# A change to a kernel

A Trainium2 kernel in raw Bass. Each change is traced through the code before it is run; then its result is given, and at the end why.

## The inputs

From the reference program:

~~~python
kernel_name = 'mk_lm_tower_d1_tok_ids768_r4_b79e98'
~~~

The reference program's inputs, by name, type and shape:

~~~text
x: int32 [2, 1024]
L0_tok_link_ids: int32 [8]
L0_tok_wte: float32 [50257, 192]
L0_tok_gamma: float32 [192]
L0_tok_beta: float32 [192]
L0_tok_W_proj: float32 [512, 192]
L0_tok_W_val: float32 [512, 192]
L0_tok_W_out: float32 [192, 512]
L0_tok_value_traces: float32 [8, 64, 64]
L0_attn_W_qkv: float32 [192, 576]
L0_attn_b_qkv: float32 [576]
L0_attn_W_proj: float32 [192, 192]
L0_attn_b_proj: float32 [192]
L0_attn_W_gp: float32 [192, 49]
L0_attn_alpha: float32 []
L0_ffn_phi: float32 [64, 16, 192]
L0_ffn_ln_g: float32 [64, 192]
L0_ffn_ln_b: float32 [64, 192]
L0_ffn_w1: float32 [64, 192, 384]
L0_ffn_b1: float32 [64, 384]
L0_ffn_w2: float32 [64, 384, 192]
L0_ffn_b2: float32 [64, 192]
~~~

## The kernel

This version passes the check below. Parts that the changes do not touch are left out, as marked.

~~~python
from contextlib import ExitStack
import concourse.bass as bass
from concourse import mybir
F32 = mybir.dt.float32
F32R = mybir.dt.float32r
I32 = mybir.dt.int32
ALU = mybir.AluOpType
ACT = mybir.ActivationFunctionType
AX = mybir.AxisListType.X
P = 128
def build(nc, a, out):
    NB, S = a["x"].shape
    D = a["L0_tok_wte"].shape[1]
# ... lines 14 to 19 left out
    DB = D - P
    Q = 64
    KT = S // P
    NT = NB * KT
# ... lines 24 to 29 left out
    NS = NE * NP
    ST = NS // P
    PAIRS = ST // 2
# ... lines 33 to 38 left out
    SCALE = float(D) ** -0.5
# ... lines 40 to 42 left out
    def sb(name, shape, dt=F32, where=None, side="left"):
        return (where or ctx).enter_context(nc.sbuf_tensor(name, shape, dt, side=side))
    def sem(name):
        return ctx.enter_context(nc.semaphore(name))
    with ctx:
        ident = sb("ident", [P, P])
# ... lines 49 to 57 left out
        mhalf = sb("mhalf", [P, 32])
# ... lines 59 to 64 left out
        rsC = sb("rsC", [P, NT])
        riC = sb("riC", [P, NT])
        nmC = sb("nmC", [P, NT])
        mxC = sb("mxC", [P, NT])
        zero = sb("zero", [P, 1])
        csq = sb("csq", [P, NB, ST])
# ... lines 71 to 76 stand in the diff
            X1L.append(sb(f"X1L{b}", [P, 2, S], F32R, where))
        def queries(b, where):
            for names, tile in ((qAh, "qAh"), (qAl, "qAl"), (qB, "qB"), (gD, "gD"), (gL, "gL"), (gP, "gP")):
                names.append(sb(f"{tile}{b}", [P, S], F32R, where))
        attn0, front0, tops = ExitStack(), ExitStack(), ExitStack()
        keys(0, attn0)
        XH = sb("XH", [P, 2, NB * SLOTS * Q], F32R, front0)
# ... lines 84 to 90 left out
        top = sb("top", [P, NS], where=tops)
        ctop = sb("ctop", [P, NS], where=tops)
# ... lines 93 to 96 left out
        XL = sb("XL", [P, 2, NB * SLOTS * Q], F32R, front1)
# ... lines 98 to 104 left out
        xs = sb("xs", [P, ST, 2 * P])
# ... lines 106 to 108 left out
        xsT = sb("xsT", [P, 2, NE, NB, NP])
# ... lines 110 to 125 left out
        idx = sb("idx", [P, NB * (KT + 1)], I32, front)
# ... lines 127 to 135 left out
        tok = sb("tok", [P, NB * (KT + 1), D], where=front)
# ... lines 137 to 169 left out
        uP = sb("uP", [P, NB, D], F32R, late)
# ... lines 171 to 197 left out
        AREA = 2 * S + S + KT * P + NB * D + KT * NS + 3 * NS + KT * XN + 8 * P
# ... lines 199 to 205 left out
        ys = sb("ys", [P, YR, NB, D])
        used = PB * P + 2 * HID + 2 * HC * P + YB * D + YR * NB * D
# ... lines 208 to 215 left out
        def bank(k, n=1):
            return ps[:, k:k + n, :].rearrange("p k c -> p (k c)")
        names = """ids_side ids_moved in_ids in_tok in_mix in_attn in_phi barrier v_chain a_chain p_chain x1l_zeroed   idx_ready
              mask_ready   cnt_ready wpt_ready setup_filled setup_taken
            ones_ready half_ready front_stats front_rstd xh_ready xT_filled xh_copied xl_ready q_filled q_squared
            q_normed q_fac qe_ready gram_done cprime_done cc_ready xm_ready update_done r1_ready traces_done
            tt_ready mix_done mm_ready xl_ones wn_ready h_filled h_stats h_rstd h_taken x1_ready x1T_filled
            x1h_ready x1l_ready pr_filled pr_taken g_gelu g_shifted g_exp gw_ready gwT_filled gwT_hi gwT_taken
            u_filled u_taken qp_filled qph_taken qpl_taken alpha_exp s_filled gw_filled s_copied z_ready e_ready
# ... lines 225 to 231 stand in the diff
        ys_stored = [sem(f"ys_stored{i}") for i in range(YB)]
        ys_loaded = [sem(f"ys_loaded{i}") for i in range(YR)]
        w1_loaded = [sem(f"w1_loaded{r}") for r in range(RING)]
        w2_loaded = [sem(f"w2_loaded{r}") for r in range(RING)]
        def loaded(g):
# ... lines 237 to 243 left out
        INNER = KT - 3
        PER_PASS = 2
        FIRST_PASS = KT + 1
        ON_POOL = [(0, 2), (0, 3), (0, 6), (0, 7), (1, 6), (1, 7)]
        ON_DVE = [(b, k) for b in range(NB) for k in range(KT) if (b, k) not in ON_POOL]
        def logit_bank(i):
            return 2 * (i % 2) if i < KT else 0
        def x2T_bank(i):
# ... lines 252 to 257 stand in the diff
            return lsr[:, k % 4 if b else k, :]
        def ls_free(eng, b, k):
            if b:
                eng.wait_ge(m["dispatched"], k + 1)
        def shifted(eng, b, k):
            if (b, k) in ON_POOL:
                eng.wait_ge(m["d_shifted"], ON_POOL.index((b, k)) + 1)
            else:
                eng.wait_ge(m["d_shifted_v"], ON_DVE.index((b, k)) + 1)
        def half_of(blk):
            b, hf = divmod(blk, S // 512)
            return b, slice(hf * 512, (hf + 1) * 512)
        def x2(i):
            return x2a[:, i, :] if i < KT else x2b[:, i - KT, :]
        def pass_tiles(s):
            if FIRST_PASS <= s < FIRST_PASS + KT // PER_PASS:
                return [PER_PASS * (s - FIRST_PASS) + k for k in range(PER_PASS)]
# ... lines 275 to 286 left out
        def store_half(eng, jj):
            o4 = out.rearrange("b (q k j) d -> b q j k d", k=KT, j=2)
            for i in range(0, NT, 4):
                b, k = divmod(i, KT)
                eng.wait_ge(m["yp_taken"], NT * (ST - 1) + i + 4)
                eng.dma_start(o4[b, :, jj, k:k + 4, :], res[jj * Q:(jj + 1) * Q, i:i + 4, :]).then_inc(m["stored"], 16)
        @block.sync
        def _(sp):
# ... lines 295 to 298 left out
            sp.dma_start(ident[:], a["c_ident"]).then_inc(m["in_ids"], 16)
            sp.dma_start(links[:], a["L0_tok_link_ids"].unsqueeze(0).broadcast_to([P, NL])).then_inc(m["in_tok"], 16)
            sp.dma_start(valid[:], a["c_valid"]).then_inc(m["in_tok"], 16)
            sp.dma_start(gam[:], a["L0_tok_gamma"].unsqueeze(0).broadcast_to([P, D])).then_inc(m["in_tok"], 16)
            sp.dma_start(bet[:], a["L0_tok_beta"].unsqueeze(0).broadcast_to([P, D])).then_inc(m["in_tok"], 16)
# ... lines 304 to 312 left out
            sp.dma_start(bproj[:], a["L0_attn_b_proj"].unsqueeze(0).broadcast_to([P, D])).then_inc(m["in_attn"], 16)
            sp.dma_start(aw[:, 0:1], a["L0_attn_alpha"].broadcast_to([P, 1])).then_inc(m["in_attn"], 16)
# ... lines 315 to 335 left out
            sp.wait_ge(m["pair_done"], PAIRS)
# ... lines 337 to 342 left out
            for g in range(NG - RING):
                sp.wait_ge(m["hid_filled"], g + 1)
# ... lines 345 to 350 left out
        def _(pool):
            pc = [0]
            def link(ins):
                pc[0] += 1
                ins.then_inc(m["p_chain"], 1)
                pool.wait_ge(m["p_chain"], pc[0])
            nc.gpsimd.memset(ones[:], 1.0).then_inc(m["ones_ready"], 1)
            link(nc.gpsimd.memset(mhalf[:], -0.5))
            nc.gpsimd.memset(XL[DB:P, 1, :].bitcast(F32), 1.0).then_inc(m["xl_ones"], 1)
            pool.wait_ge(m["idx_ready"], 1)
            def front_factors(b):
                t = slice(b * KT, (b + 1) * KT)
                pool.wait_ge(m["front_stats"], (b + 1) * KT)
                link(nc.gpsimd.tensor_scalar(ve[:, t], mv[:, t, 1], 1e-5, None, ALU.add))
                link(nc.gpsimd.tensor_tensor(rstd[:, t], ve[:, t], mhalf[:, 0:KT], ALU.pow))
                link(nc.gpsimd.tensor_tensor(nmr[:, t], mv[:, t, 0], rstd[:, t], ALU.mult))
                nc.gpsimd.tensor_scalar(nmr[:, t], nmr[:, t], -1.0, None, ALU.mult).then_inc(m["front_rstd"], 1)
            for i in range(NB * (KT + 1)):
# ... lines 369 to 371 left out
                nc.gpsimd.indirect_dma_start(
                    tok[:, i, :], None, a["L0_tok_wte"], bass.IndirectOffsetOnAxis(ap=idx[:, i:i + 1], axis=0)
                ).then_inc(gathered[i], 16)
            front_factors(1)
            pool.wait_ge(m["front_rstd"], NB)
            for b in range(NB):
                nc.gpsimd.memset(X1L[b][DB:P, 1, :].bitcast(F32), 1.0).then_inc(m["xl_ones"], 1)
            pool.wait_ge(m["xl_ones"], 1 + NB)
            def rsqrt(i, eps):
                link(nc.gpsimd.tensor_scalar(ve[:, i:i + 1], mv[:, i, 1:2], eps, None, ALU.add))
                return nc.gpsimd.tensor_tensor(rstd[:, i:i + 1], ve[:, i:i + 1], mhalf[:, 0:1], ALU.pow)
            def head_factors(i):
                pool.wait_ge(m["q_normed"], i + 1)
                link(nc.gpsimd.tensor_scalar(fac[:, i, :], ss[:, i, :], 1e-16, None, ALU.max))
                link(nc.gpsimd.tensor_tensor(fac[:, i, :], fac[:, i, :], mhalf[:, 0:HEADS], ALU.pow))
                nc.gpsimd.tensor_scalar(fac[:, i, :], fac[:, i, :], mask[:, i:i + 1], None, ALU.mult).then_inc(m["q_fac"], 1)
# ... lines 388 to 390 left out
            def ln_factors(i, eps, done):
                link(rsqrt(i, eps))
                nc.gpsimd.tensor_scalar(nmr[:, i:i + 1], mv[:, i, 0:1], rstd[:, i:i + 1], -1.0,
                                        ALU.mult, ALU.mult).then_inc(done, 1)
# ... lines 395 to 400 left out
            for b in range(NB):
                nc.gpsimd.memset(X1L[b][DB:P, 1, :].bitcast(F32), 0.0).then_inc(m["x1l_zeroed"], 1)
            pool.wait_ge(m["x1l_zeroed"], NB)
            link(nc.gpsimd.memset(x2a[:, :, 0:1], 1.0))
            nc.gpsimd.memset(X2L[DB:P, :, 1, :].bitcast(F32), 0.0).then_inc(m["ones_written"], 1)
            pool.wait_ge(m["ones_written"], 1)
            pool.wait_ge(m["ph_summed"], 1)
            link(nc.gpsimd.tensor_scalar(prs[:], pss[:], 1e-6, None, ALU.add))
            nc.gpsimd.tensor_tensor(prs[:].rearrange("p c k -> p (c k)"), prs[:].rearrange("p c k -> p (c k)"),
                                    mhalf[:, 0:2 * NP], ALU.pow).then_inc(m["ph_rsqrt"], 1)
# ... lines 411 to 434 stand in the diff
                        if n < 4:
# ... lines 436 to 442 stand in the diff
                shift(*x)
            for j in range(PAIRS):
                xs_factors(1, j)
            meet(pool, 2)
            def choose(g):
                if g >= PB:
                    pool.wait_ge(m["y_filled"], g - PB + 1)
                nc.gpsimd.tensor_copy(pick[:, g % PB, :].rearrange("p (e r) -> p e r", e=GE),
                                      sel[:, GE * g:GE * (g + 1)].bitcast(F32).unsqueeze(2).broadcast_to([P, GE, NB * NP])
# ... lines 452 to 454 left out
            for g in range(NG):
# ... lines 456 to 461 left out
                rows = slice((g % 2) * GE * NP, (g % 2 + 1) * GE * NP)
                y4 = ys_dram[g].rearrange("(j b s) d -> b j s d", b=NB, s=NP)
                for b in range(NB):
                    nc.gpsimd.dma_start(ys[rows, t % YR, b, :], y4[b]).then_inc(ys_loaded[t % YR], 16)
        @block.tensor
        def _(pe):
# ... lines 468 to 477 left out
            def permute(dst, src, n):
                for b in range(NB):
                    for jj in range(2):
                        last = mm(dst[jj * Q:(jj + 1) * Q, b * n:(b + 1) * n], ident[:, b * Q:(b + 1) * Q],
# ... lines 482 to 498 left out
            for name, lo, n in (("wpA", 0, P), ("wpB1", CB1, P), ("wpB2", CB2, DB + 2)):
                d = fill(name)
                for t in range(HP):
                    last = nc.tensor.transpose(d[0:n, t * P:(t + 1) * P], wpt[:, t, lo:lo + n], ident[:])
                filled(last)
            def prepare(name):
                if name in ("wqT", "wkT", "wvT3"):
# ... lines 506 to 508 left out
                    for c, (lo, n) in enumerate(((0, P), (P, DB))):
                        cols = slice(y * D + lo, y * D + lo + n)
                        nc.tensor.transpose(d[0:n, c * D:c * D + P], wqkA[:, cols], ident[:])
                        last = nc.tensor.transpose(d[0:n, c * D + P:(c + 1) * D], wqkB[:, cols], ident[0:DB, 0:DB])
# ... lines 513 to 523 left out
                elif name in ("tvA", "tvB"):
# ... lines 525 to 527 left out
                    for t in range(HP):
                        last = nc.tensor.transpose(d[0:n, t * P:(t + 1) * P], wv[:, t, lo:lo + n], ident[:])
                elif name in ("toA", "toB"):
                    n, rows = {"toA": (P, woA), "toB": (DB, woB)}[name]
                    d = fill(name)
                    for t in range(HP):
                        last = nc.tensor.transpose(d[:, t * n:(t + 1) * n], rows[:, t * P:(t + 1) * P], ident[0:n, 0:n])
# ... lines 535 to 541 left out
            def slots(b, s):
                lo = (b * SLOTS + s) * Q
                return slice(lo, lo + P)
            gram = bank(4)[:, 0:HP * DT].rearrange("p (t c) -> p t c", t=HP)
            cpr = bank(5)
            def tok_T(i):
# ... lines 548 to 551 left out
                nc.tensor.transpose(d[:, 0:P], xh[:, i % 3, 0:P], ident[:])
                nc.tensor.transpose(d[:, P:2 * P], xh[:, i % 3, P:P + 2 * DB], ident[:]).then_inc(m["xT_filled"], 1)
# ... lines 554 to 621 left out
            pe.wait_ge(m["wn_ready"], NB)
# ... lines 623 to 630 left out
            def x1_T(i):
# ... lines 632 to 636 left out
                nc.tensor.transpose(d[:, P:2 * P], x1t[:, i % 3, P:P + 2 * DB], ident[:]).then_inc(m["x1T_filled"], 1)
# ... lines 638 to 645 left out
            pe.wait_ge(m["xl_ones"], 1 + NB)
# ... lines 647 to 655 left out
            for blk in range(NT * P // 512):
                for c0, w in ((0, slice(0, P)), (1, slice(P, P + 2 * DB))):
# ... lines 658 to 668 left out
            for j in range(NT // 4):
                for q in range(4):
                    last = nc.tensor.transpose(bank(j)[:, q * P:(q + 1) * P], gw[:, 4 * j + q, :], ident[:])
                last.then_inc(m["gwT_filled"], 1)
            def phi_T(j):
# ... lines 674 to 677 left out
                for q in range(8):
                    last = nc.tensor.transpose(d[:, q * NE:(q + 1) * NE], phn[:, 8 * p8 + q, half * P:(half + 1) * P],
                                               ident[0:NE, 0:NE])
                last.then_inc(m["ph_filled"], 1)
            def beside_scores():
                for j in range(4):
                    phi_T(j)
                for b in range(NB):
# ... lines 686 to 693 left out
            pe.wait_ge(m["x1l_zeroed"], NB)
            def scores(i, held):
                b, k = divmod(i, KT)
                n = slice(k * P, (k + 1) * P)
                if i >= 1:
                    pe.wait_ge(m["s_copied"], i)
                if held:
                    pe.wait_ge(m["l_copied"], held[0] + 1)
                for hf in range(2):
                    d = bank(hf)
                    c = slice(hf * 512, (hf + 1) * 512)
# ... lines 705 to 712 left out
                if held:
                    pe.wait_ge(m["l_copied"], held[1] + 1)
                for hf in range(2):
                    d = bank(2 + hf)
                    c = slice(hf * 512, (hf + 1) * 512)
# ... lines 718 to 720 left out
            def turn(i):
# ... lines 722 to 725 left out
                else:
                    pe.wait_ge(m["ph_copied"], 4)
                    pe.wait_ge(m["u_taken"], NB)
                if i >= KT:
                    pe.wait_ge(m["x2l_ready"], min(KT, PER_PASS * (i - KT + 1)))
                for k in range(KT):
                    last = nc.tensor.transpose(bank(4 + k // 4)[:, (k % 4) * P:(k % 4 + 1) * P],
                                               zz[:, i % 2, k * P:(k + 1) * P], ident[:])
                    if k % 4 == 3:
                        last.then_inc(m["et_filled"], 1)
            def attend(i):
                b, k = divmod(i, KT)
                n = slice(k * P, (k + 1) * P)
# ... lines 739 to 750 left out
            def x2_T(i):
                pe.wait_ge(m["x2_ready"], i + 1)
                if 2 <= i < KT or i >= KT + 2:
                    pe.wait_ge(m["x2l_ready"], i - 1)
# ... lines 755 to 757 left out
                nc.tensor.transpose(d[:, 0:P], x2(i)[:, 1:1 + P], ident[:])
                nc.tensor.transpose(d[:, P:2 * P], x2(i)[:, 1 + P:1 + P + 2 * DB], ident[:]).then_inc(m["x2T_filled"], 1)
            def logits(i):
                pe.wait_ge(m["x2l_ready"], i + 1)
                if i == 0:
                    pe.wait_ge(m["ph_ready"], 1)
                if i < KT:
                    s = FIRST_PASS + i // PER_PASS
                    pe.wait_ge(m["z_ready"] if i % 2 else m["s_copied"], s + 1)
                elif i > KT:
                    pe.wait_ge(m["l_copied"], i)
                for hf in range(2):
                    d = bank(logit_bank(i) + hf)
                    c = slice(hf * 512, (hf + 1) * 512)
# ... lines 772 to 775 left out
                    mm(d, xHt[:, 1, :], phB[:, c], start=False, stop=False)
                    last = mm(d, xLt[:, 1, :], phB[:, c], start=False, stop=True)
                last.then_inc(m["l_filled"], 1)
            def dispatch(b, k, pairs):
                i = b * KT + k
# ... lines 781 to 787 stand in the diff
                for j in pairs:
                    for t in (2 * j, 2 * j + 1):
                        d = acc_bank(b, j)[:, (t % 2) * 256:(t % 2) * 256 + 1 + D]
# ... lines 791 to 796 stand in the diff
                    pe.wait_ge(m["xsT_ready"], j + 1)
                for half in range(2):
                    for t in (2 * j, 2 * j + 1):
                        last = nc.tensor.transpose(bank(4 + j)[:, half * 256 + (t % 2) * P:half * 256 + (t % 2 + 1) * P],
                                                   xs[:, t, half * P:(half + 1) * P], ident[:])
                last.then_inc(m["xsT_filled"], 1)
            for s in range(NT + 1):
# ... lines 804 to 814 left out
                if s == FIRST_PASS - 1:
# ... lines 816 to 822 left out
            for i in range(KT, NT):
# ... lines 824 to 826 left out
                k, half = divmod(i - KT, 2)
                last = dispatch(0, k, (2 * half, 2 * half + 1))
                if half:
                    last.then_inc(m["dispatched"], 1)
            for j in range(PAIRS):
# ... lines 832 to 841 stand in the diff
                    last = dispatch(1, k, (j,))
                last.then_inc(m["pair_done"], 1)
                if j >= 2:
                    xs_T(1, j - 2)
            xs_T(1, PAIRS - 2)
            xs_T(1, PAIRS - 1)
            meet(pe, 2)
            def hidden_bias(g):
                if g >= 1:
                    pe.wait_ge(m["hid_gelu"], g)
                pe.wait_ge(m["pick_ready"], g + 1)
                mm(bank(0)[:, 0:HID], pick[:, g % PB, :], bhl[:, 0:HID], start=True, stop=False, skip_group_check=True)
            def hidden(g):
# ... lines 855 to 862 left out
                last.then_inc(m["hid_filled"], 1)
            def hidden_T(g):
                pe.wait_ge(m["hid_gelu"], g + 1)
                if g >= 1:
                    pe.wait_ge(m["hT_ready"], g)
                for c in range(HC):
                    last = nc.tensor.transpose(bank(1)[:, c * P:(c + 1) * P], hs[:, g % 2, c:HID:HC], ident[:])
                last.then_inc(m["hT_filled"], 1)
# ... lines 871 to 874 left out
            def expert_out(g):
                r = g % RING
                pe.wait_ge(w2_loaded[r], loaded(g))
                pe.wait_ge(m["hT_ready"], g + 1)
# ... lines 879 to 883 left out
                last.then_inc(m["y_filled"], 1)
            def combine_T(u):
                t, b = divmod(u, NB)
                if u >= 1:
                    pe.wait_ge(m["cT_copied"], u)
                for k in range(KT):
                    last = nc.tensor.transpose(bank(3 + k // 4)[:, (k % 4) * P:(k % 4 + 1) * P],
                                               ec(b * KT + k)[:, t * P:(t + 1) * P], ident[:])
                last.then_inc(m["cT_filled"], 1)
            def combine(u):
                t, b = divmod(u, NB)
                pe.wait_ge(m["cT_copied"], u + 1)
                pe.wait_ge(ys_loaded[t % YR], 16 * 2 * NB * (t // YR + 1))
# ... lines 897 to 921 left out
        def _(act):
            sc = nc.scalar
            ac = [0]
            def link(ins):
                ac[0] += 1
                ins.then_inc(m["a_chain"], 1)
                act.wait_ge(m["a_chain"], ac[0])
            def normalise(i):
# ... lines 930 to 936 left out
                sc.activation(xh[:, i % 3, 0:D], tok[:, t, :], ACT.Identity, bias=nmr[:, i:i + 1], scale=rstd[:, i:i + 1])
                sc.activation(xh[:, i % 3, D:D + DB], tok[:, t, P:D], ACT.Identity, bias=nmr[:, i:i + 1],
                              scale=rstd[:, i:i + 1]).then_inc(m["xh_ready"], 1)
            def masked(i):
# ... lines 941 to 944 left out
                sc.activation(xm[:, i % 3, 0:D], xh[:, i % 3, 0:D], ACT.Copy, scale=mask[:, i:i + 1])
                sc.copy(xm[:, i % 3, D:D + 1], mask[:, i:i + 1]).then_inc(m["xm_ready"], 1)
            def hi_parts(i):
# ... lines 948 to 950 left out
                sc.copy(XH[:, :, lo:lo + P], bank(i % 2)[:, 0:2 * P].rearrange("p (h c) -> p h c", h=2)
                        ).then_inc(m["xh_copied"], 1)
            def squares(i):
# ... lines 954 to 956 left out
                sc.activation(sq[:, i % 2, :], q_bank(i), ACT.Square).then_inc(m["q_squared"], 1)
# ... lines 958 to 966 left out
            for t in range(0, HP, 2):
                last = sc.copy(mm_[:, t, :], bank(t // 2)[:, 0:D])
            last.then_inc(m["mm_ready"], 1)
            for s in range(NT + 6):
                if 4 <= s < NT + 4:
                    i = s - 4
                    act.wait_ge(m["x1T_filled"], i + 1)
                    sc.copy(X1H[i // KT][:, :, (i % KT) * P:(i % KT + 1) * P], bank(3 + i % 2)[:, 0:2 * P].rearrange("p (h c) -> p h c", h=2)
                            ).then_inc(m["x1h_ready"], 1)
                if 2 <= s < NT + 2:
# ... lines 977 to 981 left out
                    sc.activation(x1t[:, i % 3, 0:D], d[:, 0:D], ACT.Identity, bias=nmr[:, i:i + 1], scale=rstd[:, i:i + 1])
                    sc.activation(x1t[:, i % 3, D:D + DB], d[:, P:D], ACT.Identity, bias=nmr[:, i:i + 1],
                                  scale=rstd[:, i:i + 1]).then_inc(m["x1_ready"], 1)
                if s >= 6:
                    i = s - 6
                    act.wait_ge(m["pr_filled"], i + 1)
                    sc.copy(pr[:, i, :], bank(5 + i % 2)[:, 0:W2N]).then_inc(m["pr_taken"], 1)
            meet(act, 1)
            logit = pr[:, :, D:D + G]
            sc.activation(logit, logit, ACT.Gelu).then_inc(m["g_gelu"], 1)
            for j in range(2 * (NT * P // 512)):
# ... lines 993 to 995 left out
                sc.copy((qB if c0 else qAh)[b][:, n], bank(4 + j % 4)).then_inc(m["qph_taken"], 1)
                if j == 1:
                    act.wait_ge(m["g_shifted"], 1)
                    sc.activation(logit, logit, ACT.Exp).then_inc(m["g_exp"], 1)
                    sc.activation(aw[:, 1:2], aw[:, 0:1], ACT.Exp, scale=-1.0).then_inc(m["alpha_exp"], 1)
            for j in range(NT // 4):
                act.wait_ge(m["gwT_filled"], j + 1)
                b, c = half_of(j)
                sc.copy(gP[b][0:DB, c], bank(j)[0:DB, :])
                sc.copy(gD[b][:, c], bank(j)).then_inc(m["gwT_hi"], 1)
            def phi_parts(s):
                if s == 0:
                    for j in range(4):
                        half, p8 = divmod(j, 2)
                        act.wait_ge(m["ph_filled"], j + 1)
                        sc.copy(phT[:, half, :].rearrange("d (n p) -> d p n", p=NP)[:, 8 * p8:8 * p8 + 8, :],
                                bank(4 + j % 2).rearrange("d (p n) -> d p n", n=NE)).then_inc(m["ph_copied"], 1)
                if s == 1:
                    act.wait_ge(m["ph_copied"], 4)
                    act.wait_ge(m["u_filled"], NB)
                    sc.activation(phsq, phT[:], ACT.Square).then_inc(m["ph_squared"], 1)
                if s == 6:
                    act.wait_ge(m["ph_scaled"], 1)
                    sc.copy(phAh[:], phT[:, 0, :])
                    sc.copy(phB[:], phT[:, 1, :]).then_inc(m["ph_hi"], 1)
            def biased_scores(i):
# ... lines 1022 to 1024 left out
                sc.activation(scs[:], bank(0, 2), ACT.Identity, bias=pr[:, i, W2N - 1:W2N]).then_inc(m["s_copied"], 1)
            def exps(i):
                act.wait_ge(m["norm_ready"], i + 1)
                sc.activation(zz[:, i % 2, :], zz[:, i % 2, :], ACT.Exp, bias=nmx[:, i:i + 1],
                              accum_out=rsum[:, i:i + 1]).then_inc(m["e_ready"], 1)
            def turn(i):
# ... lines 1031 to 1033 left out
                sc.copy(et[:, 0:KT // 2, :].rearrange("p k c -> p (k c)"), bank(4)).then_inc(m["et_copied_a"], 1)
            def x2_tile(i):
# ... lines 1036 to 1038 left out
                def part(lo, n, at):
                    return sc.activation(x2(i)[:, at:at + n], res[:, i, lo:lo + n], ACT.Identity, bias=nmr[:, i:i + 1],
                                         scale=rstd[:, i:i + 1])
                part(0, D, 1)
                part(P, DB, 1 + D).then_inc(m["x2_ready"], 1)
            def x2_hi(i):
# ... lines 1045 to 1047 left out
                sc.copy(X2H[:, i % 2, :, :], bank(x2T_bank(i))[:, 0:2 * P].rearrange("p (h c) -> p h c", h=2)
                        ).then_inc(m["x2h_ready"], 1)
            def c_exps(i):
                act.wait_ge(m["lmax_ready"], i + 1)
                shifted(act, *divmod(i, KT))
                sc.activation(ec(i), ec(i), ACT.Exp, bias=nmC[:, i:i + 1],
                              accum_out=rsC[:, i:i + 1]).then_inc(m["c_exp"], 1)
# ... lines 1055 to 1067 stand in the diff
                    x2_tile(0)
                    x2_tile(1)
                if FIRST_PASS - 1 <= s < FIRST_PASS + KT // PER_PASS - 2:
                    x2_tile(2 * (s - FIRST_PASS + 2))
                    x2_tile(2 * (s - FIRST_PASS + 2) + 1)
                if s == FIRST_PASS - 1:
# ... lines 1074 to 1076 left out
                    if i + 2 < KT:
                        x2_hi(i + 2)
                if s == NT - 1:
                    x2_tile(KT)
                    x2_tile(KT + 1)
# ... lines 1082 to 1102 stand in the diff
                    act.wait_ge(m["hT_filled"], g - 1)
                sc.activation(hs[:, g % 2, :], bank(0)[:, 0:HID], ACT.Gelu).then_inc(m["hid_gelu"], 1)
            def c_turn(u):
                act.wait_ge(m["cT_filled"], u + 1)
                if u >= 2:
                    act.wait_ge(m["yp_filled"], KT * (u - 1))
                sc.copy(ct[:, u % 2].rearrange("p k c -> p (k c)"), bank(3, 2)).then_inc(m["cT_copied"], 1)
            gelus(0)
            for s in range(NG + LAG):
# ... lines 1112 to 1115 left out
                if s < NG:
                    act.wait_ge(m["y_ready"], s + 1)
                    sc.dma_start(ys_dram[s], ysb[:, s % YB, :]).then_inc(ys_stored[s % YB], 16)
            store_half(act, 1)
        @block.vector
        def _(dve):
            v = nc.vector
            vc = [0]
            def link(ins):
                vc[0] += 1
                ins.then_inc(m["v_chain"], 1)
                dve.wait_ge(m["v_chain"], vc[0])
            def bc(ap, shape):
                return ap.broadcast_to(shape)
# ... lines 1130 to 1132 left out
            v.tensor_copy(idx[:], bank(5)[:, 0:NB * (KT + 1)]).then_inc(m["idx_ready"], 1)
# ... lines 1134 to 1137 left out
            link(v.tensor_reduce(maskP[:], eq[:], AX, ALU.max))
            v.tensor_tensor(maskP[:], maskP[:], valid[:], ALU.mult).then_inc(m["ids_side"], 1)
# ... lines 1140 to 1142 left out
            v.tensor_reduce(msum[:], mask[:], AX, ALU.add).then_inc(m["ids_side"], 1)
            dve.wait_ge(m["ids_moved"], 3)
            link(v.tensor_scalar(cnt[:, 0:1], bank(3)[:, 0:1], float(HEADS), 1.0, ALU.mult, ALU.max))
            link(v.reciprocal(cnt[:, 1:2], cnt[:, 0:1]))
            v.tensor_scalar(cnt[:, 2:3], cnt[:, 1:2], -TRACE_DECAY * ERASE_LR, None, ALU.mult)
            v.tensor_scalar(cnt[:, 3:4], cnt[:, 1:2], TRACE_LR, None, ALU.mult).then_inc(m["cnt_ready"], 1)
            v.tensor_tensor(wpt[:, :, 0:D], wp[:], bc(gam[:].unsqueeze(1), [P, HP, D]), ALU.mult)
            v.tensor_tensor(wpt[:, :, D:D + DB], wp[:, :, P:D], bc(gam[:, P:D].unsqueeze(1), [P, HP, DB]), ALU.mult)
            link(v.tensor_tensor(wpt[:, :, CB2:CB2 + DB], wp[:, :, P:D], bc(gam[:, P:D].unsqueeze(1), [P, HP, DB]), ALU.mult))
            link(v.tensor_tensor(wp[:], wp[:], bc(bet[:].unsqueeze(1), [P, HP, D]), ALU.mult))
            v.tensor_reduce(wpt[:, :, CB2 + DB:CB2 + DB + 1], wp[:].unsqueeze(2), AX, ALU.add)
            v.tensor_reduce(wpt[:, :, CB2 + DB + 1:PC], wp[:].unsqueeze(2), AX, ALU.add).then_inc(m["wpt_ready"], 1)
# ... lines 1155 to 1161 left out
            def form_p(name, Ah, Al, B1, B2, n, copies=(None, None)):
                d = take(name)
                part = name[-2:]
                if part == "B1":
                    link(v.tensor_copy(B1[:], d[:, 0:n]))
                    taken(v.tensor_tensor(B1[DB:P, :], d[DB:P, 0:n], f(B1[DB:P, :]), ALU.subtract))
                elif part == "B2":
# ... lines 1169 to 1171 left out
                    link(v.tensor_tensor(B2[DB:DB + 2, :], d[DB:DB + 2, 0:n], f(B2[DB:DB + 2, :]), ALU.subtract))
                    taken(v.tensor_copy(B2[DB:DB + 1, :], d[DB:DB + 1, 0:n]))
                else:
# ... lines 1175 to 1177 left out
                    taken(v.tensor_tensor(Al[:], d[:, 0:n], f(Ah[:]), ALU.subtract))
            def receive(name):
                if name in ("wqT", "wkT", "wvT3"):
# ... lines 1181 to 1184 left out
                    scale = SCALE if y == 0 else 1.0
                    for c, n in enumerate((P, DB)):
                        v.tensor_scalar(w[0:n, c, 0:D], d[0:n, c * D:(c + 1) * D], scale, None, ALU.mult)
                        last = v.tensor_scalar(w[0:n, c, D:D + DB], d[0:n, c * D + P:(c + 1) * D], scale, None, ALU.mult)
                        if y != 1:
                            v.tensor_scalar(w[0:n, c, CB2:CB2 + DB], d[0:n, c * D + P:(c + 1) * D], scale, None, ALU.mult)
                            last = v.tensor_scalar(w[0:n, c, CB2 + DB:PC], bc(bcol[0:n, c, y:y + 1], [n, 2]), scale, None,
                                                   ALU.mult)
# ... lines 1193 to 1205 left out
                elif name == "bpA":
                    taken(v.tensor_scalar(bs[:, 0, :], take(name), cnt[:, 3:4], None, ALU.mult))
                else:
                    taken(v.tensor_scalar(bs[0:DB, 1, :], take(name)[0:DB, :], cnt[0:DB, 3:4], None, ALU.mult))
# ... lines 1210 to 1218 left out
            for r in range(2):
                rows = slice(r * DT, (r + 1) * DT)
                v.tensor_scalar(eyeP[rows, :], ident[rows, rows], TRACE_DECAY, None, ALU.mult)
            def lo_parts(i):
# ... lines 1223 to 1226 left out
                v.tensor_tensor(XL[:, 0, lo:lo + P], d[:, 0:P], f(XH[:, 0, lo:lo + P]), ALU.subtract)
# ... lines 1228 to 1240 left out
            def erase_q(i):
# ... lines 1242 to 1244 left out
                v.tensor_tensor(qe[:, i % 2, :].rearrange("p (h c) -> p h c", h=HEADS),
                                q_bank(i).rearrange("p (h c) -> p h c", h=HEADS),
                                bc(fac[:, i, :].unsqueeze(2), [P, HEADS, DT]), ALU.mult).then_inc(m["qe_ready"], 1)
# ... lines 1248 to 1282 left out
            dve.wait_ge(m["xl_ones"], 1 + NB)
# ... lines 1284 to 1303 left out
            v.tensor_tensor(logit, logit, bc(gm[:].unsqueeze(2), [P, NT, G]), ALU.subtract).then_inc(m["g_shifted"], 1)
            def q_lo(j):
# ... lines 1306 to 1311 left out
                else:
                    v.tensor_tensor(qAl[b][:, n], bank(4 + j % 4), f(qAh[b][:, n]), ALU.subtract).then_inc(m["qpl_taken"], 1)
# ... lines 1314 to 1320 left out
            v.tensor_tensor(gw[:, :, DB:DB + G], logit, bc(gs[:].unsqueeze(2), [P, NT, G]), ALU.mult).then_inc(m["gw_ready"], 1)
            dve.wait_ge(m["alpha_exp"], 1)
            link(v.tensor_scalar(aw[:, 2:3], aw[:, 1:2], 1.0, None, ALU.add))
            link(v.reciprocal(aw[:, 2:3], aw[:, 2:3]))
            link(v.tensor_tensor(aw[:, 3:4], aw[:, 1:2], aw[:, 2:3], ALU.mult))
            for j in range(2, 2 * (NT * P // 512)):
                q_lo(j)
            for j in range(NT // 4):
# ... lines 1329 to 1331 left out
                v.tensor_tensor(gL[b][:, c], d, f(gD[b][:, c]), ALU.subtract)
                v.tensor_tensor(gP[b][DB:P, c], d[DB:P, :], f(gD[b][DB:P, c]), ALU.subtract).then_inc(m["gwT_taken"], 1)
            def beside(s):
                if s == 0:
                    for b in range(NB):
                        d = bank(6 + b)[:, 0:D]
                        dve.wait_ge(m["u_filled"], b + 1)
                        link(v.tensor_scalar(uP[:, b, :], d, aw[:, 2:3], None, ALU.mult))
                        v.scalar_tensor_tensor(uP[DB:P, b, :], d[DB:P, :], aw[DB:P, 2:3], f(uP[DB:P, b, :]), ALU.mult,
                                               ALU.subtract).then_inc(m["u_taken"], 1)
                if s == 2:
                    dve.wait_ge(m["ph_squared"], 1)
                    v.tensor_reduce(pss[:], phsq.rearrange("d c (n p) -> d c p n", p=NP), AX, ALU.add
                                    ).then_inc(m["ph_summed"], 1)
                if s in (4, 5):
# ... lines 1347 to 1349 left out
                    last = v.tensor_tensor(w, w, bc(prs[:, s - 4, :].unsqueeze(1), [P, NE, NP]), ALU.mult)
                    if s == 5:
                        last.then_inc(m["ph_scaled"], 1)
                if s == 6:
# ... lines 1354 to 1356 left out
                    v.tensor_tensor(bhl[NE:P, :], bdup[NE:P, :], f(bhl[NE:P, :]), ALU.subtract).then_inc(m["bias_ready"], 1)
                if s == 7:
                    dve.wait_ge(m["ph_hi"], 1)
                    v.tensor_tensor(phAl[:], phT[:, 0, :], f(phAh[:]), ALU.subtract)
                if s == 8:
                    v.tensor_tensor(phB[DB:P, :], phT[DB:P, 1, :], f(phB[DB:P, :]), ALU.subtract).then_inc(m["ph_ready"], 1)
            def z_tile(i):
# ... lines 1364 to 1367 left out
                v.tensor_tensor_reduce(zz[:, i % 2, :], scs[:], bank(2, 2), 1.0, LOWEST, ALU.mult, ALU.max,
                                       zmx[:, i:i + 1]).then_inc(m["z_ready"], 1)
                dve.wait_ge(m["z_ready"], i + 1)
                v.tensor_scalar(nmx[:, i:i + 1], zmx[:, i:i + 1], -1.0, None, ALU.mult).then_inc(m["norm_ready"], 1)
# ... lines 1372 to 1376 left out
            def weight(i):
                dve.wait_ge(m["e_ready"], i + 1)
                link(v.reciprocal(rinv[:, i:i + 1], rsum[:, i:i + 1]))
                link(v.tensor_scalar(cn[:, i:i + 1], rinv[:, i:i + 1], aw[:, 3:4], None, ALU.mult))
            def finish(i):
# ... lines 1382 to 1384 left out
                v.scalar_tensor_tensor(res[:, i, :], d[:, 0:D], cn[:, i:i + 1], res[:, i, :], ALU.mult,
# ... lines 1386 to 1389 left out
            def x2_lo(i):
# ... lines 1391 to 1396 left out
                v.tensor_tensor(X2L[:, i % 2, 0, :], d[:, 0:P], f(X2H[:, i % 2, 0, :]), ALU.subtract)
                v.tensor_tensor(X2L[0:DB, i % 2, 1, :], d[0:DB, P:2 * P], f(X2H[0:DB, i % 2, 1, :]), ALU.subtract
                                ).then_inc(m["x2l_ready"], 1)
            def l_take(i):
                dve.wait_ge(m["l_filled"], i + 1)
                v.tensor_tensor_reduce(ec(i), bank(logit_bank(i), 2), bc(zero[:], [P, NS]), 1.0, LOWEST, ALU.add,
                                       ALU.max, mxC[:, i:i + 1]).then_inc(m["l_copied"], 1)
                dve.wait_ge(m["l_copied"], i + 1)
                v.tensor_scalar(nmC[:, i:i + 1], mxC[:, i:i + 1], -1.0, None, ALU.mult).then_inc(m["lmax_ready"], 1)
            def l_top(i):
# ... lines 1407 to 1409 left out
                if k == 1:
                    if b:
                        dve.wait_ge(m["ctop_ready"], b)
                    before = ec(i - 1)
                else:
                    dve.wait_ge(m["top_ready"], (KT - 1) * b + k - 1)
                    before = top[:]
                v.tensor_tensor(top[:], before, ec(i), ALU.max).then_inc(m["top_ready"], 1)
            def shift(b, k):
                dve.wait_ge(m["ctop_ready"], b + 1)
                ls_free(dve, b, k)
                v.tensor_tensor(ls(b, k), ec(b * KT + k), ctop[:], ALU.subtract).then_inc(m["d_shifted_v"], 1)
            v.memset(zero[:], 0.0)
            for s in range(NT + 1):
# ... lines 1424 to 1434 left out
                if s == FIRST_PASS - 1:
# ... lines 1436 to 1439 left out
                    if i + 2 < KT:
                        x2_lo(i + 2)
                    l_top(i)
                if s >= FIRST_PASS + KT // PER_PASS + 1:
                    for k in range(2):
# ... lines 1445 to 1452 stand in the diff
                acc = slot_sums(b, j)
                v.tensor_copy(csq[:, b, t], acc[:, :, 0])
                for q in (2 * j, 2 * j + 1):
                    last = v.bn_stats(xst6[:, b, q, :], acc[:, q % 2, 1:1 + D])
                link(last)
                v.tensor_tensor(csq[:, b, t], csq[:, b, t], csq[:, b, t], ALU.mult)
# ... lines 1459 to 1476 stand in the diff
                shape = [P, 2, 2 * EPT, NP]
                src = bank(4 + j).rearrange("d (h e s) -> d h e s", h=2, s=NP)
                dst = xsT[:, :, e, b, :]
                link(v.tensor_tensor(dst, src, bc(lnT[:, 0:2, e].unsqueeze(3), shape), ALU.mult))
                v.tensor_tensor(dst, dst, bc(lnT[:, 2:4, e].unsqueeze(3), shape), ALU.add).then_inc(m["xsT_ready"], 1)
            for i in range(KT, NT):
                l_take(i)
# ... lines 1484 to 1512 stand in the diff
                if g >= 2:
                    dve.wait_ge(m["y_filled"], g - 1)
                v.tensor_copy(hT[:, g % 2].rearrange("p c r -> p (c r)"), bank(1)[:, 0:HC * P]).then_inc(m["hT_ready"], 1)
            def y_turn(g):
                dve.wait_ge(m["y_filled"], g + 1)
# ... lines 1518 to 1520 left out
            def add_up(u):
                t, b = divmod(u, NB)
                for k in range(KT):
                    q, i = u * KT + k, b * KT + k
                    dve.wait_ge(m["yp_filled"], q + 1)
                    if t:
                        dve.wait_ge(m["yp_taken"], NT * (t - 1) + i + 1)
                    v.scalar_tensor_tensor(res[:, i, :], bank(5 + q % 3)[:, 0:D], riC[:, i:i + 1], res[:, i, :],
                                           ALU.mult, ALU.add).then_inc(m["yp_taken"], 1)
            for s in range(NG + LAG):
# ... lines 1531 to 1536 stand in the diff
          "L0_tok_W_out", "L0_tok_value_traces", "L0_attn_W_qkv", "L0_attn_b_qkv", "L0_attn_W_proj",
          "L0_attn_b_proj", "L0_attn_W_gp", "L0_attn_alpha", "L0_ffn_phi"]
EXPERTS = 4
def packed(ln_g, ln_b, w1, b1, w2, b2):
# ... lines 1541 to 1581 left out
~~~

## The check

Each version is built for the chip and then run in the instruction-level simulator with its race detector on. The run must end, and the outputs must be finite and agree with the reference within bounds. A version can fail by a data race, a semaphore race, a deadlock, NaN or inf, wrong values, a read of memory that it has not written, or a refusal by the build. The simulator fills memory that was never written with NaN and refuses most reads of bytes that still belong to an earlier tile.

## Change 1, to the kernel above

~~~diff
--- before.py
+++ after.py
@@ -71,6 +71,8 @@
         xst6 = sb("xst6", [P, NB, ST, 6])
         xmv = sb("xmv", [P, NB, ST, 2])
         xve = sb("xve", [P, NB, ST])
+        xnb = sb("xnb", [P, NB, ST])
+        colm = sb("colm", [P, ST])
         X1H, X1L, qAh, qAl, qB, gD, gL, gP = ([] for _ in range(8))
         def keys(b, where):
             X1H.append(sb(f"X1H{b}", [P, 2, S], F32R, where))
@@ -225,7 +227,7 @@
             et_filled et_copied_a et_copied_v o_filled o_taken norm_ready ph_filled ph_copied ph_squared ph_summed
             ph_rsqrt ph_scaled ph_hi f_stats f_rstd ph_ready ones_written x2_ready x2T_filled x2h_ready x2l_ready l_filled
             l_copied lmax_ready c_exp top_ready ctop_ready bias_ready pick_ready d_shifted d_shifted_v d_exp dispatched pair_done xs_stats
-            xs_rstd xs_norm xsT_filled xsT_ready hid_filled hid_gelu hT_filled hT_ready y_filled
+            xs_rstd top_turned col_max ctop_filled xs_norm xsT_filled xsT_ready hid_filled hid_gelu hT_filled hT_ready y_filled
             y_ready cT_filled cT_copied yp_filled yp_taken stored""".split()
         m = {n: sem(n) for n in names}
         gathered = [sem(f"gathered{i}") for i in range(NB * (KT + 1))]
@@ -252,6 +254,8 @@
             return 4 + i % 2 if i < KT else 2 + i % 2
         def acc_bank(b, j):
             return bank(j if b else 4 + j)
+        def slot_sums(b, j):
+            return acc_bank(b, j).rearrange("p (t c) -> p t c", c=256)
         def ec(i):
             return (ec1 if i >= KT else ec0)[:, i % KT, :]
         def ls(b, k):
@@ -411,24 +415,23 @@
             def x2_factors(i):
                 pool.wait_ge(m["f_stats"], i + 1)
                 ln_factors(i, 1e-5, m["f_rstd"])
-            def all_tokens_top(b):
-                pool.wait_ge(m["top_ready"], (KT - 1) * (b + 1))
-                if b:
-                    pool.wait_ge(m["d_shifted"], len([x for x in ON_POOL if x[0] == 0]))
-                    pool.wait_ge(m["d_shifted_v"], len([x for x in ON_DVE if x[0] == 0]))
+            def all_tokens_top():
+                pool.wait_ge(m["top_ready"], KT - 1)
                 nc.gpsimd.partition_all_reduce(ctop[:], top[:], P, bass.bass_isa.ReduceOp.max).then_inc(m["ctop_ready"], 1)
+                pool.wait_ge(m["ctop_ready"], 1)
+            def xs_factors(b, j):
+                t = slice(2 * j, 2 * j + 2)
+                pool.wait_ge(m["xs_stats"], PAIRS * b + j + 1)
+                link(nc.gpsimd.tensor_tensor(xve[:, b, t], xve[:, b, t], mhalf[:, 0:2], ALU.pow))
+                nc.gpsimd.tensor_tensor(xnb[:, b, t], xnb[:, b, t], xve[:, b, t], ALU.mult).then_inc(m["xs_rstd"], 1)
+            def shift(b, k):
                 pool.wait_ge(m["ctop_ready"], b + 1)
-            def shift(b, k):
                 ls_free(pool, b, k)
                 nc.gpsimd.tensor_tensor(ls(b, k), ec(b * KT + k), ctop[:], ALU.subtract).then_inc(m["d_shifted"], 1)
-            def xs_factors(b, j):
-                pool.wait_ge(m["xs_stats"], PAIRS * b + j + 1)
-                nc.gpsimd.tensor_tensor(xve[:, b, 2 * j:2 * j + 2], xve[:, b, 2 * j:2 * j + 2], mhalf[:, 0:2], ALU.pow
-                                        ).then_inc(m["xs_rstd"], 1)
             for s in range(1, NT + 1):
                 x2_factors(s - 1)
                 if s == FIRST_PASS + KT // PER_PASS - 1:
-                    all_tokens_top(0)
+                    all_tokens_top()
                 if s >= FIRST_PASS + KT // PER_PASS + 1:
                     for k in range(2):
                         n = 2 * (s - FIRST_PASS - KT // PER_PASS - 1) + k
@@ -436,7 +439,6 @@
                             shift(*ON_POOL[n])
             pool.wait_ge(m["et_filled"], 2 * NT)
             nc.gpsimd.memset(x2b[:, :, 0:1], 1.0).then_inc(m["ones_written"], 1)
-            all_tokens_top(1)
             for j in range(PAIRS):
                 xs_factors(0, j)
             for x in ON_POOL[4:]:
@@ -781,7 +783,7 @@
                 pe.wait_ge(m["d_exp"], i + 1)
                 if k == 0:
                     if b:
-                        pe.wait_ge(m["l_copied"], NT)
+                        pe.wait_ge(m["ctop_ready"], 2)
                         pe.wait_ge(m["ones_written"], 2)
                     else:
                         pe.wait_ge(m["o_taken"], NT)
@@ -791,6 +793,19 @@
                         last = mm(d, ls(b, k)[:, t * P:(t + 1) * P], x2(i)[:, 0:1 + D], start=(k == 0 and t % 2 == 0),
                                   stop=(k == KT - 1), skip_group_check=True)
                 return last
+            def top_T():
+                pe.wait_ge(m["l_copied"], NT)
+                pe.wait_ge(m["top_ready"], 2 * (KT - 1))
+                for t in range(ST):
+                    last = nc.tensor.transpose(bank(t // 4)[:, (t % 4) * P:(t % 4 + 1) * P], top[:, t * P:(t + 1) * P], ident[:])
+                last.then_inc(m["top_turned"], 1)
+            def top_row():
+                pe.wait_ge(m["col_max"], 1)
+                pe.wait_ge(m["x2l_ready"], NT)
+                for t in range(ST):
+                    last = mm(bank(2 + t // 4)[:, (t % 4) * P:(t % 4 + 1) * P], colm[:, t:t + 1].broadcast_to([P, P]), ident[:],
+                              start=True, stop=True)
+                last.then_inc(m["ctop_filled"], 1)
             def xs_T(b, j):
                 pe.wait_ge(m["xs_norm"], PAIRS * b + j + 1)
                 if b:
@@ -832,10 +847,15 @@
                 for k in range(KT // 2, KT):
                     last = dispatch(0, k, (j,))
                 last.then_inc(m["pair_done"], 1)
+                if j == 0:
+                    top_T()
+                if j == 1:
+                    top_row()
             dispatch(1, 0, range(PAIRS)).then_inc(m["dispatched"], 1)
+            dispatch(1, 1, range(PAIRS)).then_inc(m["dispatched"], 1)
             for j in range(PAIRS):
                 xs_T(0, j)
-            for k in range(1, INNER):
+            for k in range(2, INNER):
                 dispatch(1, k, range(PAIRS)).then_inc(m["dispatched"], 1)
             for j in range(PAIRS):
                 for k in range(INNER, KT):
@@ -1055,13 +1075,26 @@
             def d_exps(b, k):
                 shifted(act, b, k)
                 sc.activation(ls(b, k), ls(b, k), ACT.Exp).then_inc(m["d_exp"], 1)
-            SHIFTED = FIRST_PASS + KT // PER_PASS + 1
+            def windows(ap):
+                return bass.AP(ap.tensor, ap.offset, ap=[list(ap.ap[0]), [DB, 2], [1, P]])
+            def xs_norm(b, j):
+                act.wait_ge(m["xs_rstd"], PAIRS * b + j + 1)
+                if b:
+                    act.wait_ge(m["xsT_filled"], j + 1)
+                for q in (2 * j, 2 * j + 1):
+                    last = sc.activation(xs[:, q, :].rearrange("p (h c) -> p h c", h=2),
+                                         windows(slot_sums(b, j)[:, q % 2, 1:1 + D]), ACT.Identity,
+                                         bias=xnb[:, b, q:q + 1], scale=xve[:, b, q:q + 1])
+                last.then_inc(m["xs_norm"], 1)
             for s in range(NT + 1):
                 if s < NT:
                     biased_scores(s)
                 if s >= 1:
                     turn(s - 1)
                 phi_parts(s)
+                if s == NT - 1:
+                    d_exps(0, 0)
+                    d_exps(0, 1)
                 if s < NT:
                     exps(s)
                 if s == FIRST_PASS - 2:
@@ -1082,21 +1115,34 @@
                 if s == NT:
                     x2_hi(KT)
                     x2_hi(KT + 1)
-                if s >= SHIFTED:
-                    d_exps(0, 2 * (s - SHIFTED))
-                    d_exps(0, 2 * (s - SHIFTED) + 1)
             for i in range(KT, NT):
                 if i + 2 < NT:
                     x2_tile(i + 2)
+                if i == KT:
+                    d_exps(0, 2)
+                    d_exps(0, 3)
+                if i + 2 < NT:
                     x2_hi(i + 2)
-                k = 2 * (NT + 1 - SHIFTED) + i - KT
-                if k < KT:
-                    d_exps(0, k)
-                c_exps(i - KT)
+                if i > KT and i - KT + 3 < KT:
+                    d_exps(0, i - KT + 3)
+                if i > KT:
+                    c_exps(i - KT - 1)
+            act.wait_ge(m["ctop_filled"], 1)
+            act.wait_ge(m["d_shifted"], len([x for x in ON_POOL if x[0] == 0]))
+            act.wait_ge(m["d_shifted_v"], len([x for x in ON_DVE if x[0] == 0]))
+            sc.copy(ctop[:], bank(2, 2)).then_inc(m["ctop_ready"], 1)
             for k in range(KT):
                 d_exps(1, k)
+                if k < PAIRS:
+                    xs_norm(0, k)
+            c_exps(KT - 1)
+            for k in range(KT // 2):
                 c_exps(KT + k)
+            for j in range(PAIRS):
+                xs_norm(1, j)
             meet(act, 2)
+            for k in range(KT // 2, KT):
+                c_exps(KT + k)
             def gelus(g):
                 act.wait_ge(m["hid_filled"], g + 1)
                 if g >= 2:
@@ -1445,8 +1491,6 @@
                         n = 2 * (s - FIRST_PASS - KT // PER_PASS - 1) + k
                         if n < 4:
                             shift(*ON_DVE[n])
-            def slot_sums(b, j):
-                return acc_bank(b, j).rearrange("p (t c) -> p t c", c=256)
             def xs_stats(b, j):
                 t = slice(2 * j, 2 * j + 2)
                 dve.wait_ge(m["pair_done"], PAIRS * b + j + 1)
@@ -1459,18 +1503,9 @@
                 for q in (2 * j, 2 * j + 1):
                     last = v.bn_aggr(xmv[:, b, q, :], xst6[:, b, q, :])
                 link(last)
+                v.tensor_scalar(xnb[:, b, t], xmv[:, b, t, 0], -1.0, None, ALU.mult)
                 v.scalar_tensor_tensor(xve[:, b, t], csq[:, b, t], 1e-5, xmv[:, b, t, 1], ALU.mult, ALU.add
                                        ).then_inc(m["xs_stats"], 1)
-            def windows(ap):
-                return bass.AP(ap.tensor, ap.offset, ap=[list(ap.ap[0]), [DB, 2], [1, P]])
-            def xs_norm(b, j):
-                dve.wait_ge(m["xs_rstd"], PAIRS * b + j + 1)
-                if b:
-                    dve.wait_ge(m["xsT_filled"], j + 1)
-                for q in (2 * j, 2 * j + 1):
-                    last = v.tensor_scalar(xs[:, q, :].rearrange("p (h c) -> p h c", h=2), windows(slot_sums(b, j)[:, q % 2, 1:1 + D]),
-                                           xmv[:, b, q, 0:1], xve[:, b, q:q + 1], ALU.subtract, ALU.mult)
-                last.then_inc(m["xs_norm"], 1)
             def xsT_tiles(b, j):
                 dve.wait_ge(m["xsT_filled"], PAIRS * b + j + 1)
                 e = slice(2 * EPT * j, 2 * EPT * (j + 1))
@@ -1484,29 +1519,25 @@
                 if i + 2 < NT:
                     x2_lo(i + 2)
                 l_top(i)
-            for j in range(PAIRS - 1):
-                xs_stats(0, j)
+            xs_stats(0, 0)
+            dve.wait_ge(m["top_turned"], 1)
+            v.tensor_reduce(colm[:], bank(0, 2).rearrange("p (t c) -> p t c", c=P), AX, ALU.max).then_inc(m["col_max"], 1)
+            xs_stats(0, 1)
             shift(1, 0)
-            xs_norm(0, 0)
-            xs_stats(0, PAIRS - 1)
-            xs_norm(0, 1)
             shift(1, 1)
-            xs_norm(0, 2)
-            xs_norm(0, 3)
+            xs_stats(0, 2)
+            shift(1, 2)
+            xs_stats(0, 3)
+            shift(1, 3)
             for j in range(PAIRS):
-                shift(1, 2 + j)
                 xsT_tiles(0, j)
-            xs_stats(1, 0)
-            for j in range(1, PAIRS):
+                if j < 2:
+                    shift(1, 4 + j)
+            for j in range(PAIRS):
                 xs_stats(1, j)
-                xs_norm(1, j - 1)
-                if j >= 2:
-                    xsT_tiles(1, j - 2)
-            xs_norm(1, PAIRS - 1)
-            for j in (PAIRS - 2, PAIRS - 1):
-                xsT_tiles(1, j)
-            dve.wait_ge(m["c_exp"], NT)
-            v.reciprocal(riC[:], rsC[:])
+                if j >= 1:
+                    xsT_tiles(1, j - 1)
+            xsT_tiles(1, PAIRS - 1)
             meet(dve, 2)
             def h_turn(g):
                 dve.wait_ge(m["hT_filled"], g + 1)
@@ -1531,6 +1562,9 @@
                 if s < NG:
                     h_turn(s)
                     y_turn(s)
+                if s == 1:
+                    dve.wait_ge(m["c_exp"], NT)
+                    v.reciprocal(riC[:], rsC[:])
                 if s >= LAG:
                     add_up(s - LAG)
 INPUTS = ["x", "L0_tok_link_ids", "L0_tok_wte", "L0_tok_gamma", "L0_tok_beta", "L0_tok_W_proj", "L0_tok_W_val",
~~~

### Trace

1. Hunks in order.
   - New SBUF `xnb` [P, NB, ST] and `colm` [P, ST]; semaphores `top_turned`, `col_max`, `ctop_filled`; `slot_sums` is hoisted to builder scope.
   - Pool: `all_tokens_top` serves batch 0 only; `xs_factors` also multiplies `xnb`; the second call is gone.
   - PE: the batch-1 first dispatch waits on `ctop_ready` 2; `top_T` (banks 0, 1) and `top_row` (banks 2, 3) are added; `dispatch(1, 1)` moves before `xs_T(0, j)`.
   - Act: `xs_norm` arrives, `d_exps`/`c_exps` are reordered, `ctop` is copied, and four `c_exps` follow `meet(act, 2)`.
   - DVE: loses `xs_norm`, gains the `colm` reduction, reorders shifts, and moves the `riC` reciprocal to `s == 1`.

2. Sizes. `bank(0, 2)` is 1024 columns and `half_of` with the two `hf` halves gives S = 1024, so KT = 8, NT = 16 for NB = 2. NS = 1024, ST = 8, PAIRS = 4, FIRST_PASS = 9, INNER = 5. `ON_DVE` is (0,0),(0,1),(0,4),(0,5),(1,0)..(1,5). The new SBUF is 64 + 32 bytes per partition; the total cannot be formed from the printed lines.

3. Does the new maximum equal the old one? Tile t of `top_T` gives out[c, p] = top[p, 128t + c]. The reduction over the last axis gives colm[c, t], the maximum over partitions. `top_row` has lhsT[k, m] = colm[k, t] and rhs = identity, so out[m, n] = colm[n, t] on every m. Columns (t % 4)*128 of bank 2 + t//4 then match `sc.copy(ctop[:], bank(2, 2))`. Both operands start at partition 0, are F32 tiles and K = 128. Four `start=True` writes share a bank, but the Trainium skill (PSUM) says `first_mm` clears bits and not data, and none of the four is added to later. Values agree.

4. Are banks 0 to 3 free for this? Banks 0, 1 last held logits; `pe.wait_ge(m["l_copied"], NT)` covers their reader. Banks 2, 3 held `x2_T` for i >= 8; `x2l_ready` NT covers the DVE reads. The DVE read subtracts `X2H`, the Act copy's result; the wait between those two is in left-out lines. `top` is final at `top_ready` 14, and nothing writes it later. `dispatch(1, 0)` writes banks 0..3 after `ctop_ready` 2, which follows the Act copy of banks 2, 3, and PE already passed `col_max` for banks 0, 1. Closed.

5. Can `ctop` be overwritten while batch 0 still reads it? Act waits for `d_shifted` >= 4 and `d_shifted_v` >= 4. DVE's (0,0),(0,1) run at s = 14, (0,4),(0,5) at s = 15; Pool's four run likewise. All eight batch-0 reads are done. `ctop_ready` has two incrementers, but Act's is causally after Pool's, because batch-1 `l_top` at k = 1 waits for `ctop_ready` 1 and `top_T` waits for its results. No wait can be met by the wrong one.

6. `d_exp` must rise in tile order. Act: s = 15 gives (0,0),(0,1); i = 8 gives (0,2),(0,3); i = 9..12 give (0,4)..(0,7); then (1,0)..(1,7). The first two wait for DVE's s = 14 shifts, while Act's s = 14 `exps` and s = 15 `turn(14)` are already behind it. PE's `dispatch(0, 2)` at i = 12 needs count 3, raised at Act i = 8. `c_exps(i - 9)` covers 0..6 for i = 9..15, then 7, then 8..11, then 12..15: sixteen in all.

7. Is there a cycle in the tail? PE: pair 0, `top_T`, pair 1, `top_row` (needs `col_max`), pairs 2 and 3, `dispatch(1,0)`, `dispatch(1,1)`, `xs_T(0,*)`. DVE: `xs_stats(0,0)` needs pair 0, the reduction needs `top_turned`, `xs_stats(0,1)` needs pair 1, then `shift(1,0)` needs Act's `ctop`, which needs `top_row` and the batch-0 shifts.
   Act then alternates `d_exps(1,k)` and `xs_norm(0,k)`. For k = 2, DVE has run `xs_stats(0,2)` and `shift(1,2)` without needing `xsT`; for k = 3 likewise. `shift(1,4)` wants `dispatched` 5 and `shift(1,5)` wants 6; both dispatches now precede `xs_T(0,0)`, and need `d_exp` 9 and 10, the first also `ctop_ready` 2 and `ones_written` 2. DVE stands at `xsT_tiles(0,0)` first, which needs `xs_T(0,0)` and so `xs_norm(0,0)`: raised.
   Pool's `shift(1,6)` and `(1,7)` want 7 and 8, from `dispatch(1,2)` and `(1,3)` after `xs_T(0,3)`; that needs `xs_norm(0,3)`, placed before `d_exps(1,4)`. Last: `xs_stats(1,0)` after `pair_done` 5, Pool factors, Act `xs_norm(1,0)`, PE `xs_T(1,0)` after j = 2, DVE `xsT_tiles(1,0)`. No cycle.

8. Do `ls` slots hold? Batch 1 uses k % 4. `shift(1,0)` waits `dispatched` 1, so `dispatch(0,0)` has read slot 0. `shift(1,4)` waits 5, so `dispatch(1,0)` has. The last, `shift(1,7)`, waits 8 = `dispatch(1,3)`. Closed.

9. `xs_norm` on ScalarE. Old: (x - mean) * r. New: r*x + xnb with xnb = -mean * r. DVE writes `xnb` after `link(last)` and before the instruction that raises `xs_stats`; the DVE queue is strict FIFO. Pool links the `pow` before multiplying. Act waits `xs_rstd`. ScalarE reads PSUM, and bias and scale are [P, 1] F32 in SBUF. The windows are columns 0..127 and DB..DB+127 within D. `xs_T(0,j)` overwrites bank 4 + j after `xs_norm`, and DVE's statistics precede that. For b = 1, `xsT_filled` j + 1 guards `xs`. Closed.

10. Late `c_exps(12..15)` after `meet(act, 2)`: `combine_T` reads `ec` with no `c_exp` wait. Is this a race? Act issues these before `gelus(0)`, so `hid_gelu` 1 implies them, and PE's `hidden_T(0)` waits `hid_gelu` 1. The PE loop that places `combine_T` is left out; the DVE loop runs `add_up(s - LAG)` behind expert s, so the combine side trails the hidden side. PE reading `ec` before `hidden_T(0)` is not shown. The tiles themselves stay live, because `combine_T` needs them.

11. `riC` is written by DVE at s = 1 without `link`, and read as a scalar in `add_up`. The Trainium skill (Vector engine) warns that such a same-engine read can be stale. For LAG >= 2, at s = 2 `h_turn(2)` raises `hT_ready` 3 after the reciprocal, PE's `expert_out(2)` waits it, and DVE's `y_turn(2)` waits `y_filled` 3 before `add_up(0)`. That orders them. LAG = 1 would leave it open; its value is left out. `combine(0)` needs groups 0 and 1 through a DRAM round trip (`16 * 2 * NB`), which makes a lag of at least 2 the natural reading. `c_exp` NT comes from Act before `gelus(0)`, so the wait at s = 1 cannot stall.

12. Weighing. No printed line leads to a failure. The riskiest accesses are the late `ec` writes, closed by `hid_gelu` for a combine behind `hidden_T(0)`, and the unlinked `riC`, closed by `y_filled` for LAG >= 2. What remains is left-out constants and the SBUF total. The forecast is that the version passes.

Verdict before the run: it passes the check (chance of passing: 80 in 100).

### Result

The version passed the check. It also gave the right result on a Trainium2 chip.

## Why change 1 passed

A near version deadlocked:

~~~text
DeadlockException: Deadlock detected!
simulate(): machine quiescent with 57 timeline(s) still parked — deadlock:
  core 0 I-2657: parked on SemWait { wait: SyncWait { sync_type: semaphore, id: 210, ant_name: Some("xs_norm"), wait_mode: sem_ge_imm, wait_value: Some(4), wait_reg: None }, receive_overhead_ns: 29 }
  core 0 I-4418: parked on SemWait { wait: SyncWait { sync_type: semaphore, id: 200, ant_name: Some("d_shifted"), wait_mode: sem_ge_imm, wait_value: Some(5), wait_reg: None }, receive_overhead_ns: 8 }
[cut]
~~~

From that version to this one:

~~~diff
--- before.py
+++ after.py
@@ -1134,6 +1134,6 @@
             for k in range(KT):
                 d_exps(1, k)
-                if k % 2 == 0:
-                    xs_norm(0, k // 2)
+                if k < PAIRS:
+                    xs_norm(0, k)
             c_exps(KT - 1)
             for k in range(KT // 2):
~~~

The place where it could most easily have broken is the Act loop that interleaves `d_exps(1, k)` with `xs_norm(0, k)`. `if k < PAIRS:` followed by `xs_norm(0, k)` puts all four normalisations ahead of `d_exps(1, 4)`.

The near version used `if k % 2 == 0:` and `xs_norm(0, k // 2)`, so `xs_norm(0, 3)` came only at k = 6, behind `d_exps(1, 4)`, `d_exps(1, 5)` and `d_exps(1, 6)`. The message shows `xs_norm` awaited at 4, which is `xs_T(0, 3)` on PE, and `d_shifted` at 5, which only `shifted(act, 1, 6)` asks for: `ON_POOL.index((1, 6)) + 1` = 5. So Act had passed k = 5 and reached `d_exps(1, 6)`, still before `xs_norm(0, 3)`.

Pool's `shift(1, 6)` stands in `ls_free` for `dispatched` 7. The seventh increment is `dispatch(1, 2)`, which PE issues after `xs_T(0, 3)`. The ring is Act, Pool, PE, Act; the engines, and Pool's wait, are read from the code, since the printed part of the message names only two of the semaphores.

The deciding rule comes from the code: each engine's program order plus these waits must form no cycle. In the passing version `xs_norm(0, 3)` follows `d_exps(1, 3)`, whose shift needs `dispatched` 4 only.

The trace in hindsight. Step 7 decided it: it names `shift(1,6)` wanting 7 from `dispatch(1,2)` after `xs_T(0,3)`, and `xs_norm(0,3)` "placed before `d_exps(1,4)`". That is the ring the near version closed.



Steps 10 and 11 rested on left-out lines: where PE places `combine_T`, and the value of LAG, partly guessed from the DRAM round trip. Step 4 left the `x2_lo` wait open, and step 2 left the SBUF total open. The pass settles that the build found space and that the simulator's race detector met no fault in these places. The chip gave the right result too, which does not prove the unlinked `riC` ordered on every schedule.

To carry over. When work is moved into another engine's in-order loop, list for each wait in that loop the iteration whose increment feeds it, and check that nothing the producer needs is issued later in the same loop, above all where a ring of slots is released by a third engine.
